# Earlier start of the first attention units: split operands of q re-laid in regC, and the hand-over from the QK projection to attention reordered on GpSimd and ScalarE

A Trainium2 kernel in raw Bass, reviewed for correctness before it was run.

## The reference

~~~python
import numpy as np
import jax
import jax.numpy as jnp
def _softmax(x, axis=-1):
    return jax.nn.softmax(x, axis=axis)
def _gelu(x):
    return jax.nn.gelu(x, approximate=True)
def _silu(x):
    return jax.nn.silu(x)
def _sigmoid(x):
    return jax.nn.sigmoid(x)
def _layernorm(x, axis=-1, eps=1e-05):
    m = jnp.mean(x, axis=axis, keepdims=True)
    v = jnp.var(x, axis=axis, keepdims=True)
    return (x - m) / jnp.sqrt(v + eps)
def _scatter_add(tgt, idx, src, axis=0):
    return tgt.at[idx].add(src)
def _segment_sum(src, seg, n):
    return jax.ops.segment_sum(src, seg, n)
kernel_name = 'mk_cond_resid_d4_seqx_r8_33adcc'
def setup_inputs(seed: int=0):
    np.random.seed(seed)
    _w = jnp.asarray
    def _rec_inputs():
        import jax
        import jax.numpy as jnp
        _rk = jax.random.key(seed)
        x = -7.109e-05 + 0.9999 * jax.random.normal(jax.random.fold_in(_rk, 1), (64, 32, 512), jnp.float32)
        _lenS = 32 - jax.random.randint(jax.random.fold_in(_rk, 7), (64,), 0, max(1, 32 // 4) + 1, jnp.int32)
        _lenS2 = 32 - jax.random.randint(jax.random.fold_in(_rk, 8), (64,), 0, max(1, 32 // 4) + 1, jnp.int32)
        itok_B_0_15 = jax.random.randint(jax.random.fold_in(_rk, 11), (64,), 0, 16, jnp.int32)
        itok_B_6_15 = jax.random.randint(jax.random.fold_in(_rk, 12), (64,), 6, 16, jnp.int32)
        itok_Bx16_0_63 = jax.random.randint(jax.random.fold_in(_rk, 13), (64, 16), 0, 64, jnp.int32)
        itok_B_207_1644 = jax.random.randint(jax.random.fold_in(_rk, 14), (64,), 207, 1645, jnp.int32)
        return (x, itok_B_0_15, itok_B_6_15, itok_Bx16_0_63, itok_B_207_1644)
    x, itok_B_0_15, itok_B_6_15, itok_Bx16_0_63, itok_B_207_1644 = _rec_inputs()
    def _L0_cond_setup():
        import jax, jax.numpy as jnp
        import numpy as np
        B, C, T = (64, 32, 512)
        S, D = (16, 32)
        key = jax.random.key(seed)
        k1, k2, k3 = jax.random.split(key, 3)
        x = jax.random.normal(k1, (B, C, T), dtype=jnp.float32)
        condition = jax.random.randint(k2, (B,), 0, S, dtype=jnp.int64)
        bound = float(np.sqrt(6.0 / C))
        weights = jax.random.uniform(k3, (S, C, D), dtype=jnp.float32, minval=-bound, maxval=bound)
        return {'x': x, 'condition': condition, 'weights': weights}
    _L0_cond_all = _L0_cond_setup()
    _L0_cond_in = {k: v for k, v in _L0_cond_all.items() if k in ('weights',)}
    del _L0_cond_all
    def _L1_cond_setup():
        import jax, jax.numpy as jnp
        import numpy as np
        B, S, D_IN, D_OUT = (4, 256, 512, 512)
        RANK, MAX_LORAS = (16, 32)
        key = jax.random.key(seed)
        ks = jax.random.split(key, 6)
        x = jax.random.normal(ks[0], (B, S, D_IN), dtype=jnp.float32)
        adapter_ids = jax.random.randint(ks[1], (B,), 0, MAX_LORAS)
        base_weight = jax.random.normal(ks[2], (D_OUT, D_IN), dtype=jnp.float32) * D_IN ** (-0.5)
        base_bias = jax.random.normal(ks[3], (D_OUT,), dtype=jnp.float32) * 0.01
        lora_A_w = jax.random.normal(ks[4], (MAX_LORAS, RANK, D_IN), dtype=jnp.float32) * D_IN ** (-0.5)
        lora_B_w = jax.random.normal(ks[5], (MAX_LORAS, D_OUT, RANK), dtype=jnp.float32) * RANK ** (-0.5)
        return {'x': x, 'adapter_ids': adapter_ids, 'base_weight': base_weight, 'base_bias': base_bias, 'lora_A_w': lora_A_w, 'lora_B_w': lora_B_w}
    _L1_cond_all = _L1_cond_setup()
    _L1_cond_in = {k: v for k, v in _L1_cond_all.items() if k in ('base_weight', 'base_bias', 'lora_A_w', 'lora_B_w')}
    del _L1_cond_all
    def _L2_cond_setup():
        import jax, jax.numpy as jnp
        import numpy as np
        B, S, HID = (4, 128, 512)
        D, HQ, HK = (128, 32, 8)
        PAGES, PSIZE, NPP = (64, 32, 16)
        THETA = 10000.0
        EPS = 1e-06
        SCALE = 1.0 / float(np.sqrt(D))
        def _rmsnorm(t, w):
            var = jnp.mean(t * t, axis=-1, keepdims=True)
            return t * jax.lax.rsqrt(var + EPS) * w
        def _rope(t, pos):
            inv_freq = 1.0 / THETA ** (jnp.arange(0, D, 2, dtype=jnp.float32) / D)
            freqs = pos[..., None].astype(jnp.float32) * inv_freq
            cos = jnp.cos(freqs)[:, :, None, :]
            sin = jnp.sin(freqs)[:, :, None, :]
            t1, t2 = (t[..., :D // 2], t[..., D // 2:])
            return jnp.concatenate([t1 * cos - t2 * sin, t2 * cos + t1 * sin], axis=-1)
        key = jax.random.key(seed)
        ks = jax.random.split(key, 10)
        x = jax.random.normal(ks[0], (B, S, HID), jnp.float32)
        Wq = jax.random.normal(ks[1], (HQ * D, HID), jnp.float32) * 0.02
        Wk = jax.random.normal(ks[2], (HK * D, HID), jnp.float32) * 0.02
        Wv = jax.random.normal(ks[3], (HK * D, HID), jnp.float32) * 0.02
        Wo = jax.random.normal(ks[4], (HID, HQ * D), jnp.float32) * 0.02
        q_norm_w = jax.random.uniform(ks[5], (D,), jnp.float32)
        k_norm_w = jax.random.uniform(ks[6], (D,), jnp.float32)
        k_cache = jax.random.normal(ks[7], (PAGES, PSIZE, HK, D), jnp.float32)
        v_cache = jax.random.normal(ks[8], (PAGES, PSIZE, HK, D), jnp.float32)
        block_table = jnp.arange(B * NPP, dtype=jnp.int32).reshape(B, NPP)
        cache_seqlens = jax.random.randint(ks[9], (B,), 0, 475).astype(jnp.int32)
        return dict(x=x, Wq=Wq, Wk=Wk, Wv=Wv, Wo=Wo, q_norm_w=q_norm_w, k_norm_w=k_norm_w, k_cache=k_cache, v_cache=v_cache, block_table=block_table, cache_seqlens=cache_seqlens)
    _L2_cond_all = _L2_cond_setup()
    _L2_cond_in = {k: v for k, v in _L2_cond_all.items() if k in ('Wq', 'Wk', 'Wv', 'Wo', 'q_norm_w', 'k_norm_w', 'k_cache', 'v_cache')}
    del _L2_cond_all
    def _L3_cond_setup():
        import jax, jax.numpy as jnp
        import numpy as np
        NUM_CONDITIONS = 16
        IN_CH = 32
        OUT_CH = 32
        B = 64
        T = 512
        key = jax.random.key(seed)
        k_x, k_w, k_c = jax.random.split(key, 3)
        x = jax.random.normal(k_x, (B, IN_CH, T), dtype=jnp.float32)
        bound = float(np.sqrt(6.0 / IN_CH))
        weights = jax.random.uniform(k_w, (NUM_CONDITIONS, IN_CH, OUT_CH), dtype=jnp.float32, minval=-bound, maxval=bound)
        condition = jax.random.randint(k_c, (B,), 0, NUM_CONDITIONS, dtype=jnp.int64)
        return {'x': x, 'weights': weights, 'condition': condition}
    _L3_cond_all = _L3_cond_setup()
    _L3_cond_in = {k: v for k, v in _L3_cond_all.items() if k in ('weights',)}
    del _L3_cond_all
    return {'x': x, 'itok_B_0_15': itok_B_0_15, 'itok_B_6_15': itok_B_6_15, 'itok_Bx16_0_63': itok_Bx16_0_63, 'itok_B_207_1644': itok_B_207_1644, 'L0_cond_weights': _L0_cond_in['weights'], 'L1_cond_base_weight': _L1_cond_in['base_weight'], 'L1_cond_base_bias': _L1_cond_in['base_bias'], 'L1_cond_lora_A_w': _L1_cond_in['lora_A_w'], 'L1_cond_lora_B_w': _L1_cond_in['lora_B_w'], 'L2_cond_Wq': _L2_cond_in['Wq'], 'L2_cond_Wk': _L2_cond_in['Wk'], 'L2_cond_Wv': _L2_cond_in['Wv'], 'L2_cond_Wo': _L2_cond_in['Wo'], 'L2_cond_q_norm_w': _L2_cond_in['q_norm_w'], 'L2_cond_k_norm_w': _L2_cond_in['k_norm_w'], 'L2_cond_k_cache': _L2_cond_in['k_cache'], 'L2_cond_v_cache': _L2_cond_in['v_cache'], 'L3_cond_weights': _L3_cond_in['weights']}
def reference(x, itok_B_0_15, itok_B_6_15, itok_Bx16_0_63, itok_B_207_1644, L0_cond_weights, L1_cond_base_weight, L1_cond_base_bias, L1_cond_lora_A_w, L1_cond_lora_B_w, L2_cond_Wq, L2_cond_Wk, L2_cond_Wv, L2_cond_Wo, L2_cond_q_norm_w, L2_cond_k_norm_w, L2_cond_k_cache, L2_cond_v_cache, L3_cond_weights):
    import jax
    import jax.numpy as jnp
    def _L0_cond_ref(x, condition, weights):
        import jax, jax.numpy as jnp
        import numpy as np
        B, C, T = (64, 32, 512)
        S, D = (16, 32)
        W = weights[condition]
        return jnp.einsum('bct,bcd->bdt', x, W)
    def _L1_cond_ref(x, adapter_ids, base_weight, base_bias, lora_A_w, lora_B_w):
        import jax, jax.numpy as jnp
        import numpy as np
        B, S, D_IN, D_OUT = (4, 256, 512, 512)
        RANK, MAX_LORAS = (16, 32)
        result = jnp.einsum('bsd,od->bso', x, base_weight) + base_bias
        A = lora_A_w[adapter_ids]
        Bw = lora_B_w[adapter_ids]
        h = jnp.einsum('bsd,brd->bsr', x, A)
        lora_out = jnp.einsum('bsr,bor->bso', h, Bw)
        result = result + lora_out
        return result.astype(x.dtype)
    def _L2_cond_ref(x, Wq, Wk, Wv, Wo, q_norm_w, k_norm_w, k_cache, v_cache, block_table, cache_seqlens):
        import jax, jax.numpy as jnp
        import numpy as np
        B, S, HID = (4, 128, 512)
        D, HQ, HK = (128, 32, 8)
        PAGES, PSIZE, NPP = (64, 32, 16)
        THETA = 10000.0
        EPS = 1e-06
        SCALE = 1.0 / float(np.sqrt(D))
        def _rmsnorm(t, w):
            var = jnp.mean(t * t, axis=-1, keepdims=True)
            return t * jax.lax.rsqrt(var + EPS) * w
        def _rope(t, pos):
            inv_freq = 1.0 / THETA ** (jnp.arange(0, D, 2, dtype=jnp.float32) / D)
            freqs = pos[..., None].astype(jnp.float32) * inv_freq
            cos = jnp.cos(freqs)[:, :, None, :]
            sin = jnp.sin(freqs)[:, :, None, :]
            t1, t2 = (t[..., :D // 2], t[..., D // 2:])
            return jnp.concatenate([t1 * cos - t2 * sin, t2 * cos + t1 * sin], axis=-1)
        bsz, seqlen, _ = x.shape
        q = jnp.einsum('bsd,ed->bse', x, Wq).reshape(bsz, seqlen, HQ, D)
        k = jnp.einsum('bsd,ed->bse', x, Wk).reshape(bsz, seqlen, HK, D)
        v = jnp.einsum('bsd,ed->bse', x, Wv).reshape(bsz, seqlen, HK, D)
        q = _rmsnorm(q, q_norm_w)
        k = _rmsnorm(k, k_norm_w)
        pos = cache_seqlens[:, None] + jnp.arange(seqlen)[None, :]
        q = _rope(q, pos)
        k = _rope(k, pos)
        L = NPP * PSIZE
        kc = k_cache[block_table].reshape(bsz, L, HK, D)
        vc = v_cache[block_table].reshape(bsz, L, HK, D)
        k_all = jnp.concatenate([kc, k], axis=1)
        v_all = jnp.concatenate([vc, v], axis=1)
        valid_c = jnp.arange(L)[None, :] < cache_seqlens[:, None]
        valid = jnp.concatenate([valid_c, jnp.ones((bsz, seqlen), dtype=bool)], axis=1)
        rep = HQ // HK
        k_all = jnp.repeat(k_all, rep, axis=2)
        v_all = jnp.repeat(v_all, rep, axis=2)
        scores = jnp.einsum('bqhd,bkhd->bhqk', q, k_all) * SCALE
        scores = jnp.where(valid[:, None, None, :], scores, -1e+30)
        probs = jax.nn.softmax(scores, axis=-1)
        o = jnp.einsum('bhqk,bkhd->bqhd', probs, v_all)
        o = o.reshape(bsz, seqlen, HQ * D)
        return jnp.einsum('bse,de->bsd', o, Wo)
    def _L3_cond_ref(x, weights, condition):
        import jax, jax.numpy as jnp
        import numpy as np
        NUM_CONDITIONS = 16
        IN_CH = 32
        OUT_CH = 32
        B = 64
        T = 512
        W = weights[condition]
        return jnp.einsum('bct,bcd->bdt', x, W)
    x = x + _L0_cond_ref(x, itok_B_0_15, L0_cond_weights)
    x = x + _L1_cond_ref(x, itok_B_6_15, L1_cond_base_weight, L1_cond_base_bias, L1_cond_lora_A_w, L1_cond_lora_B_w)
    x = x + _L2_cond_ref(x, L2_cond_Wq, L2_cond_Wk, L2_cond_Wv, L2_cond_Wo, L2_cond_q_norm_w, L2_cond_k_norm_w, L2_cond_k_cache, L2_cond_v_cache, itok_Bx16_0_63, itok_B_207_1644)
    x = x + _L3_cond_ref(x, L3_cond_weights, itok_B_0_15)
    return x
_drawn_inputs = setup_inputs
def setup_inputs(seed=0):
    import zlib
    import numpy as np
    out = dict(_drawn_inputs(seed))
    spreads = {}
    factors = {'L1_cond_base_bias': 8.0,
     'L2_cond_Wq': 4.15,
     'L2_cond_Wk': 8.0,
     'L2_cond_Wv': 8.0,
     'L2_cond_q_norm_w': 7.211,
     'L2_cond_k_norm_w': 8.0,
     'L2_cond_k_cache': 4.24}
    for name, (base, spread) in spreads.items():
        noise = np.random.default_rng([zlib.crc32(name.encode()), seed]).standard_normal(out[name].shape)
        drawn = base * np.exp(spread * noise) if base else spread * noise
        out[name] = jnp.asarray(drawn.astype(out[name].dtype))
    for name, factor in factors.items():
        out[name] = (out[name] * factor).astype(out[name].dtype)
    return out
~~~

## The kernel before

This version passed the check below.

Parts that the change does not touch are left out, as marked.

~~~python
from contextlib import ExitStack
import concourse.bass as bass
import numpy as np
from concourse import mybir
F32 = mybir.dt.float32
F32R = mybir.dt.float32r
I32 = mybir.dt.int32
ALU = mybir.AluOpType
ACT = mybir.ActivationFunctionType
B, C, T = 64, 32, 512
D, HQ, HK = 128, 32, 8
REP = HQ // HK
PAGES, PSIZE, NPP = 64, 32, 16
L = NPP * PSIZE
RANK, LORAS = 16, 32
CONDS = 16
P = 128
BT = P // C
NT = B // BT
HC = T // P
KW = (NPP + 1) * PSIZE
QKB = HQ // 4 + HK // 4
VB = HK // 4
UG = BT * HK
NU = B * HK
SPLIT_AT = 5
SPLIT_LAG = 4
FIRST_AT = {8: 0, 13: 1}
LAG = 3
ROT = 24
H2 = HQ // 2
WO_AT = {UG - 2: 0, UG - 1: 2, 0: 4, 1: 6, 2: 8, 3: 11, 4: 14, 5: H2}
LOW = 11
WO_SPLIT = 8
SCALE = 1.0 / float(np.sqrt(D))
EPS = 1e-6
NEG = -1e30
TWO_PI = 2.0 * np.pi
C1 = 6.28125
C2 = float(np.float32(1.93500518798828125e-3))
C3 = float(np.float32(TWO_PI - 6.28125 - 1.93500518798828125e-3))
ROUND = 1.5 * 2.0 ** 23
PI_IN = float(np.nextafter(np.float32(np.pi), np.float32(0)))
def ge(eng, sem, val):
    if not isinstance(val, int) or val > 0:
        eng.wait_ge(sem, val)
def build(nc, x, cond_row, id_row, bt_row, idx_pages, seq_tok, seq_all, w0, w3, wb, bias,
          lora_a, lora_b, wqk, wv, wo, qn, kn, kT_cache, v_cache, ident_c, iota_c, row_c, invf_c,
          hmask_c, out):
    ctx = ExitStack()
    with ctx:
        def sb(name, shape, dt=F32):
            return ctx.enter_context(nc.sbuf_tensor(name, shape, dt))
        def rounded(name, region_at, offset, n):
            return nc.alloc_sbuf_tensor_at(name, [P, n], F32R, offset=region_at + 4 * offset)
        def sem(name):
            return ctx.enter_context(nc.semaphore(name))
        qkT_d = nc.dram_tensor("qkT_d", (B, D, QKB, P), F32, kind="Internal").ap()
        v_d = nc.dram_tensor("v_d", (REP, NT * P, VB, D), F32, kind="Internal").ap()
        oT_d = nc.dram_tensor("oT_d", (NT, D, BT, T), F32, kind="Internal").ap()
        x2_d = nc.dram_tensor("x2_d", (NT, P, T), F32, kind="Internal").ap()
        atA = -(-nc.sbuf_base // 32) * 32
        regA = sb("regA", [P, HQ * T])
        x2T_hi, x2T_lo = (rounded(f"x2T_{part}", atA, i * HC * NT * P, HC * NT * P)[:, :].rearrange("p (c n) -> p c n", c=HC)
                          for i, part in enumerate(("hi", "lo")))
        WSZ = H2 * T
        wo_hi, wo_lo = (rounded(f"wo_{part}", atA, i * WSZ, WSZ)[:, :] for i, part in enumerate(("hi", "lo")))
        wo_raw = regA[:, WSZ:2 * WSZ]
        KSZ, VSZ, OSZ = (NPP + 1) * HK * PSIZE, 4 * HK * D, VB * D
        KV = KSZ + VSZ + OSZ
        atK = -(-nc.sbuf_base // 32) * 32
        regK = sb("regK", [P, 2 * KV])
        k_sb = [regK[:, i * KV:i * KV + KSZ].rearrange("p (s h t) -> p s h t", s=NPP + 1, h=HK) for i in range(2)]
        v_sb = [regK[:, i * KV + KSZ:i * KV + KSZ + VSZ].rearrange("p (k n) -> p k n", k=4) for i in range(2)]
        vo_sb = [regK[:, i * KV + KSZ + VSZ:(i + 1) * KV] for i in range(2)]
        wo3_raw = regK[:, 0:WSZ]
        wo3_lo = rounded("wo3_lo", atK, 0, WSZ)[:, :]
        o3_raw = [regK[:, KV + i * H2 * P:KV + (i + 1) * H2 * P] for i in range(2)]
        o3_parts = [rounded(f"o3_{part}", atK, KV + (2 + i) * H2 * P, H2 * P)[:, :] for i, part in enumerate(("hi", "lo"))]
        tabs = regK[:, KV:KV + 4 * NT * D].rearrange("p (k t d) -> p k t d", k=4, t=NT)
        at = [0]
        def inK(n):
            at[0] += n
            assert at[0] <= 2 * KV
            return regK[:, at[0] - n:at[0]]
        x2_sb = [inK(T) for _ in range(4)]
        wb_lo = rounded("wb_lo", atK, at[0], HC * T)[:, :]
        wb_sb = inK(HC * T)
        x_sb = [inK(T) for _ in range(4)]
        x1_sb = [inK(T) for _ in range(4)]
        x1T_sb = [inK(T) for _ in range(4)]
        bd0 = [inK(P) for _ in range(4)]
        a4 = [inK(BT * HC * RANK).rearrange("p (c n) -> p c n", c=HC) for _ in range(4)]
        b4 = [inK(T) for _ in range(4)]
        hT = [inK(P) for _ in range(4)]
        w0_sb = inK(CONDS * C).rearrange("p (k d) -> p k d", k=CONDS)
        la_sb = inK(LORAS * HC * RANK).rearrange("p (k n) -> p k n", k=LORAS)
        CSZ = 27 * T + KW
        atC = -(-nc.sbuf_base // 32) * 32
        regC = sb("regC", [P, CSZ])
        at[0] = 0
        def inC(n):
            at[0] += n
            assert at[0] <= CSZ
            return regC[:, at[0] - n:at[0]]
        def parts(name, n):
            at[0] += n
            assert at[0] <= CSZ
            return rounded(name, atC, at[0] - n, n)[:, :]
        w_hi = [parts(f"w_hi{i}", HC * T) for i in range(2)]
        w_raw = [regC[:, at[0] + i * HC * T:at[0] + (i + 1) * HC * T] for i in range(2)]
        w_lo = [parts(f"w_lo{i}", HC * T) for i in range(2)]
        t12 = [inC(T) for _ in range(4)]
        t1_sb = [t12[i].rearrange("p (h d) -> p h d", h=4) for i in range(2)]
        t2_sb = [t12[2 + i].rearrange("p (h d) -> p h d", h=4) for i in range(2)]
        trig = [regC[:, 4 * HC * T + i * NT * (D // 2):4 * HC * T + (i + 1) * NT * (D // 2)] for i in range(2)]
        wb_hi = rounded("wb_hi", atC, 4 * HC * T, HC * T)[:, :]
        qr_sb = [inC(T) for _ in range(4)]
        x1T_hi, x1T_lo = ([rounded(f"x1T_{part}{i}", atC, at[0] - 2 * T + (2 * k + i) * T, T)[:, :] for i in range(2)]
                          for k, part in enumerate(("hi", "lo")))
        st_sb = [inC(T) for _ in range(2)]
        sq_sb = inC(T)
        qn_sb = qr_sb[0].rearrange("p (k d) -> p k d", k=4)[:, 0:2, :]
        hmask = qr_sb[0][0:BT * RANK, 2 * P:3 * P]
        invf, seqi = qr_sb[0][:, 3 * P:3 * P + D // 2], qr_sb[0][:, 3 * P + D // 2:4 * P].bitcast(I32)
        idxi = qr_sb[1][:, 0:B * 4].bitcast(I32)
        at[0] = 0
        q_sb = [inC(HK * P) for _ in range(2)]
        oT_hi = parts("oT_hi", H2 * P)
        k_hi, k_lo, q_hi, q_lo = zip(*([parts(f"{name}{i}", n) for name, n in (("k_hi", KW), ("k_lo", KW), ("q_hi", P), ("q_lo", P))]
                                       for i in range(2)))
        o_st = inC(T)
        x2r = inC(T)
        po_sb = [inC(P) for _ in range(2)]
        p_next = [inC(KW) for _ in range(3)]
        pT_sb = [inC(L) for _ in range(2)]
        pTo_sb = inC(4 * P)
        oT_lo = parts("oT_lo", H2 * P)
        at[0] = 27 * T
        p_sb = [inC(KW)] + p_next
        o3_hi, o3_lo = ((y, x) for x, y in zip((oT_hi, oT_lo), o3_parts))
        xy = [o_st, x2r]
        ones = sb("ones", [P, P])
        mask = [sb(f"mask{i}", [P, KW]) for i in range(2)]
        ident = sb("ident", [P, P])
        iota = sb("iota", [P, L])
        rowc = sb("rowc", [P, 1])
        seqt = sb("seqt", [P, NT], I32)
        pos = sb("pos", [P, NT])
        seqf = sb("seqf", [P, B])
        HD = D // 2
        ang, turns, red = (regK[:, KV + (i + 4) * NT * HD:KV + (i + 5) * NT * HD] for i in range(3))
        idx_all = sb("idx_all", [P, (B + 1) * 4], I32)
        idx = [sb(f"idx{i}", [P, 4], I32) for i in range(4)]
        cond = sb("cond", [1, B], I32)
        ids = sb("ids", [1, B], I32)
        btab = sb("btab", [1, B * NPP], I32)
        w3_sb = sb("w3_sb", [P, CONDS, C])
        bd3 = [pT_sb[i][:, 0:P] for i in range(2)]
        ss = sb("ss", [P, 4, 4])
        sd = sb("sd", [P, 4, 4])
        rstd = sb("rstd", [P, 4, 4])
        epsc = sb("epsc", [P, 1])
        nmx = sb("nmx", [P, 4])
        rs = sb("rs", [P, 4])
        rinv = sb("rinv", [P, 4])
        hold = sb("hold", [P, 4])
        S = [ctx.enter_context(nc.psum_tensor(f"S{i}", [P, 1024], F32)) for i in range(2)]
        bank4 = [ctx.enter_context(nc.psum_tensor(f"bank{i}", [P, 512], F32)) for i in range(4, 8)]
        bank = [S[0][:, 0:512], S[0][:, 512:1024], S[1][:, 0:512], S[1][:, 512:1024]] + [b[:, :] for b in bank4]
        pT, oP, yP = bank[4:6], bank[6], bank[7]
        S0 = 512 - 9 * PSIZE
        scores = [S[i][:, S0:S0 + KW] for i in range(2)]
        s_ids, s_const, s_late = sem("s_ids"), sem("s_const"), sem("s_late")
        s_w0, s_la, s_wb, s_bias = sem("s_w0"), sem("s_la"), sem("s_wb"), sem("s_bias")
        s_wbhi, s_wblo = sem("s_wbhi"), sem("s_wblo")
        s_x1hi, s_x1lo = sem("s_x1hi"), sem("s_x1lo")
        s_bin = [sem(f"s_bin{j}") for j in range(4)]
        s_xin = [sem(f"s_xin{j}") for j in range(4)]
        s_ones, s_zero, s_zero3 = sem("s_ones"), sem("s_zero"), sem("s_zero3")
        s_pick = [sem(f"s_pick{j}") for j in range(4)]
        s_pick0 = [sem(f"s_pick0{j}") for j in range(4)]
        s_mm0, s_x1, s_tx1, s_x1T = sem("s_mm0"), sem("s_x1"), sem("s_tx1"), sem("s_x1T")
        s_hmm, s_hT, s_mm1, s_x2 = sem("s_hmm"), sem("s_hT"), sem("s_mm1"), sem("s_x2")
        s_tx2, s_x2T = sem("s_tx2"), sem("s_x2T")
        s_x2st = [sem(f"s_x2st{j}") for j in range(4)]
        s_ang, s_sin, s_tab, s_dve = sem("s_ang"), sem("s_sin"), sem("s_tab"), sem("s_dve")
        s_idx0 = sem("s_idx0")
        s_w, s_whi, s_wlo = sem("s_w"), sem("s_whi"), sem("s_wlo")
        s_x2lo = sem("s_x2lo")
        s_khi, s_klo = sem("s_khi"), sem("s_klo")
        s_vp, s_vc = sem("s_vp"), sem("s_vc")
        s_vst = [sem(f"s_vst{i}") for i in range(2)]
        s_pj, s_ss, s_sd, s_rstd = sem("s_pj"), sem("s_ss"), sem("s_sd"), sem("s_rstd")
        s_rot, s_qr, s_tq, s_qT = sem("s_rot"), sem("s_qr"), sem("s_tq"), sem("s_qT")
        s_qst = [sem(f"s_qst{i}") for i in range(2)]
        s_wo_in, s_wohi, s_wolo = sem("s_wo_in"), sem("s_wohi"), sem("s_wolo")
        s_idx = sem("s_idx")
        s_k = [sem(f"s_k{i}") for i in range(2)]
        s_v = [sem(f"s_v{i}") for i in range(2)]
        s_vs = [sem(f"s_vs{i}") for i in range(2)]
        s_qhi, s_qp = sem("s_qhi"), sem("s_qp")
        s_mask, s_qk, s_mx, s_exp, s_ri, s_p = (sem(f"s_{x}") for x in ("mask", "qk", "mx", "exp", "ri", "p"))
        s_ta, s_tb, s_evA, s_evB = sem("s_ta"), sem("s_tb"), sem("s_evA"), sem("s_evB")
        s_pv, s_po = sem("s_pv"), sem("s_po")
        s_ohi, s_oev, s_ost, s_ostst = sem("s_ohi"), sem("s_oev"), sem("s_ost"), sem("s_ostst")
        s_wo, s_x2r, s_x2y, s_x2yst = sem("s_wo"), sem("s_x2r"), sem("s_x2y"), sem("s_x2yst")
        s_o3 = [sem(f"s_o3{i}") for i in range(2)]
        s_xy = [sem(f"s_xy{i}") for i in range(2)]
        s_o3hi, s_o3lo, s_wo3, s_x3 = sem("s_o3hi"), sem("s_o3lo"), sem("s_wo3"), sem("s_x3")
        s_bd3 = [sem(f"s_bd3{i}") for i in range(2)]
        s_l3, s_out, s_outst = sem("s_l3"), sem("s_out"), sem("s_outst")
        LATE = 16 * 10
        KLOAD = 16 * (NPP + 2)
        block = ctx.enter_context(nc.Block())
        def tile(i, j):
            return i + j // 4, j % 4, i * 4 + j
        def k_low(engine, b, h, u, slots):
            lo, hi = (k[u % 2].rearrange("p (s t) -> p s t", t=PSIZE)[:, slots, :] for k in (k_lo, k_hi))
            return engine.tensor_tensor(lo, k_sb[b][:, slots, h, :], hi.bitcast(F32), ALU.subtract)
        @block.sync
        def _(sp):
            SP = [mybir.EngineType.SP]
# ... lines 224 to 379 left out
            turn_over(NT - 4, 0, True)
            turn_over(NT - 3, 1, False)
            for i in range(2):
                store_out(NT - 2 + i, i)
            sp.wait_ge(s_outst, 16 * NT)
        @block.gpsimd
        def _(pool):
            PL = [mybir.EngineType.Pool]
            pool.wait_ge(s_ids, 32)
            pool.wait_ge(s_la, 16)
            def pick(i, j):
                ge(pool, s_hmm, i * 4 - 3 + j)
                _, rows = nc.values_load_multi_w_load_instructions(
                    ids[0:1, bass.ds(i * 16 + 4 * j, BT)], engines=PL, min_val=0, max_val=LORAS - 1)
                for b in range(BT):
                    nc.gpsimd.tensor_copy(a4[j][:, :, b * RANK:(b + 1) * RANK],
                                          la_sb[:, bass.ds(rows[b], 1), :].rearrange("p a (c r) -> p (a c) r", c=HC))\
                        .then_inc(s_pick[j], 1)
            for j in range(4):
                pick(0, j)
            with pool.Fori(1, NT // 4) as i:
                for j in range(4):
                    pick(i, j)
            pool.wait_ge(s_x2T, NT)
            for j in range(4):
                pool.wait_ge(s_x2st[j], 16 * (NT // 4))
            def next_idx(b, k):
                nc.gpsimd.tensor_copy(idx[k][:], idx_all[:, bass.ds(b * 4, 4)]).then_inc(s_idx, 1)
            def gather_v(k, par, m):
                nc.gpsimd.indirect_dma_start(
                    out=v_sb[par][:, m, :], out_offset=None, in_=v_cache,
                    in_offset=bass.IndirectOffsetOnAxis(ap=idx[k][:, m:m + 1], axis=0)).then_inc(s_v[par], 16)
            nc.gpsimd.memset(ones[:], 1.0).then_inc(s_ones, 1)
            pool.wait_ge(s_ones, 5)
            pool.wait_ge(s_idx0, 1)
            next_idx(0, 0)
            next_idx(1, 1)
            next_idx(2, 2)
            pool.wait_ge(s_idx, 2)
            for m in range(4):
                gather_v(0, 0, m)
            def add_halves(e, t):
                pool.wait_ge(s_rot, e * NT + t + 1)
                ge(pool, s_tq, e * NT + t - 3)
                qv = qr_sb[t % 4].rearrange("p (h d) -> p h d", h=4)
                for lo, hi in ((0, HD), (HD, 0)):
                    nc.gpsimd.tensor_tensor(qv[:, :, lo:lo + HD], t1_sb[t % 2][:, :, lo:lo + HD],
                                            t2_sb[t % 2][:, :, hi:hi + HD], ALU.add).then_inc(s_qr, 1)
            for t in range(NT):
                add_halves(0, t)
            with pool.Fori(1, QKB - 1) as e:
                for t in range(NT):
                    add_halves(e, t)
            def split_q(n, u, pair):
                b, h = u // HK % 2, u % HK
                if h == 0:
                    pool.wait_ge(s_k[b], pair * KLOAD + KLOAD)
                ge(pool, s_qk, n - 1)
                q = q_sb[b][:, h * P:(h + 1) * P]
                nc.gpsimd.tensor_tensor(q_hi[u % 2], q, ones[:], ALU.mult).then_inc(s_qhi, 1)
                pool.wait_ge(s_qhi, n + 1)
                nc.gpsimd.tensor_tensor(q_lo[u % 2], q, q_hi[u % 2].bitcast(F32), ALU.subtract)
                pool.wait_ge(s_khi, n + 1)
                k_low(nc.gpsimd, b, h, u, slice(LOW, NPP + 1)).then_inc(s_qp, 1)
            def step(g, u):
                n = g * UG + u
                fixed = isinstance(n, int)
                if not (fixed and n + 4 >= NU):
                    split_q(n + 4, u + 4, g * 2 + (u + 4) // (2 * HK))
                k, m = (u - 10) // HK, (u - 10) % HK
                if m < 4 and not (fixed and not 2 <= g * BT + k + 2 < B):
                    if m == 0:
                        b = g * BT + (k + 2)
                        pool.wait_ge(s_idx, b + 1)
                        pool.wait_ge(s_po, g * (2 * BT) + 2 * (k + 1))
                        next_idx(b + 1, (k + 3) % 4)
                    gather_v((k + 2) % 4, k % 2, m)
            for t in range(NT):
                add_halves(QKB - 1, t)
                if t == NT - 4:
                    split_q(0, 0, 0)
            split_q(1, 1, 0)
            pool.wait_ge(s_tq, QKB * NT)
            nc.gpsimd.memset(pTo_sb, 0.0).then_inc(s_ones, 1)
            for u in range(2, 4):
                split_q(u, u, 0)
            for m in range(4):
                gather_v(1, 1, m)
            for u in range(ROT):
                step(0, u)
            with pool.Fori(0, NT - 1) as g:
                for u in range(ROT, UG):
                    step(g, u)
                for u in range(ROT):
                    step(g + 1, u)
            for u in range(ROT, UG):
                step(NT - 1, u)
            pool.wait_ge(s_po, NU // 4)
            for i in range(2):
                nc.gpsimd.memset(bd3[i], 0.0).then_inc(s_zero3, 1)
        @block.scalar
        def _(act):
            def pick(dst, table, tile, done):
                _, cs = nc.values_load_multi_w_load_instructions(
                    cond[0:1, bass.ds(tile * BT, BT)], engines=[mybir.EngineType.Activation], min_val=0, max_val=CONDS - 1)
                for b in range(BT):
                    at = slice(b * C, (b + 1) * C)
                    nc.scalar.copy(dst[at, at], table[at, bass.ds(cs[b], 1), :].rearrange("p a d -> p (a d)")).then_inc(done, 1)
            def x1_turned(i, j):
                i, j, t = tile(i, j)
                act.wait_ge(s_tx1, t + 1)
                nc.scalar.copy(x1T_sb[j], bank[4]).then_inc(s_x1T, 1)
                act.wait_ge(s_x1T, t + 1)
                nc.scalar.copy(x1T_hi[j % 2], x1T_sb[j]).then_inc(s_x1hi, 1)
            def pick0(i, j):
                i, j, t = tile(i, j)
                pick(bd0[j], w0_sb, t, s_pick0[j])
            def x2_turned(i, j):
                i, j, t = tile(i, j)
                act.wait_ge(s_tx2, t + 1)
                nc.scalar.copy(x2T_hi[:, :, bass.ds(t * P, P)],
                               bank[6 + j % 2].rearrange("p (c n) -> p c n", c=HC)).then_inc(s_x2T, 1)
                act.dma_start(x2_d[bass.ds(t, 1)].rearrange("a p n -> p (a n)"), x2_sb[j]).then_inc(s_x2st[j], 16)
            def split_w(block, k, c):
                if c == 0:
                    act.wait_ge(s_w, 16 * block + 16)
                at = slice(c * T, (c + 1) * T)
                nc.scalar.copy(w_hi[k][:, at], w_raw[k][:, at]).then_inc(s_whi, 1)
            def round1a(i, first, last):
                for j in range(4):
                    if not (last and j == 3):
                        x1_turned(i, j + 1)
                    if not last:
                        pick0(i, j + 4)
                    if not (first and j == 0):
                        x2_turned(i, j - 1)
                    if last:
                        for c in range(2):
                            split_w(j // 2, j // 2, j % 2 * 2 + c)
            for dst, src in ((ident[:], ident_c), (hmask, hmask_c)):
                act.dma_start(dst, src).then_inc(s_const, 16)
            act.wait_ge(s_ids, 32)
            act.wait_ge(s_w0, 16)
            act.wait_ge(s_zero, 4)
            for j in range(4):
                pick0(0, j)
            x1_turned(0, 0)
            act.wait_ge(s_wb, 16)
            for c in range(HC):
                nc.scalar.copy(wb_hi[:, c * T:(c + 1) * T], wb_sb[:, c * T:(c + 1) * T]).then_inc(s_wbhi, 1)
            round1a(0, True, False)
            with act.Fori(1, NT // 4 - 1) as i:
                round1a(i, False, False)
            round1a(NT // 4 - 1, False, True)
            x2_turned(NT // 4 - 1, 3)
            for j in range(VB):
                for t in range(NT):
                    u = j * NT + t
                    act.wait_ge(s_vp, u + 1)
                    ge(act, s_vst[t % 2], 16 * (u // 2))
                    nc.scalar.copy(st_sb[t % 2], bank[t % 4]).then_inc(s_vc, 1)
                    if j == 1 and 0 <= t - SPLIT_AT < HC:
                        split_w(VB, 0, t - SPLIT_AT)
                if j == 0:
                    for k in range(2):
                        act.wait_ge(s_ang, k + 1)
                        nc.scalar.activation(trig[k], trig[k], ACT.Sin).then_inc(s_sin, 1)
            def squares(e, t):
                act.wait_ge(s_pj, e * NT + t + 1)
                for h in range(4):
# ... lines 550 to 552 left out
                act.wait_ge(s_ss, e * NT + t + 1)
                nc.scalar.activation(sd[:, t % 4, :], ss[:, t % 4, :], ACT.Sqrt, bias=epsc[:], scale=1.0 / D).then_inc(s_sd, 1)
            def evac(e, t):
                act.wait_ge(s_tq, e * NT + t + 1)
                ge(act, s_qst[t % 2], e * 128 + 16 * (t // 2))
                nc.scalar.copy(st_sb[t % 2].rearrange("p (b h s) -> p h b s", b=BT, h=4),
                               bank[4 + t % 2].rearrange("p (h b s) -> p h b s", h=4, b=BT)).then_inc(s_qT, 1)
            def ahead(e, t):
                return (e, t + LAG) if t + LAG < NT else (e + 1, t + LAG - NT)
            for j in range(2):
                act.wait_ge(s_vst[j], 16 * VB * NT // 2)
            act.wait_ge(s_tab, 1)
            for t in range(LAG):
                squares(0, t)
            def block_qk(e, k):
                for t in range(NT):
                    squares(*ahead(e, t))
                    evac(e, t)
                    if 0 <= t - SPLIT_AT < HC:
                        split_w(e + (VB + 1), 1 - k, t - SPLIT_AT)
            block_qk(0, 0)
            with act.Fori(0, QKB // 2 - 1) as ee:
                block_qk(ee * 2 + 1, 1)
                block_qk(ee * 2 + 2, 0)
            def split_k(n, u, pair):
                b, h = u // HK % 2, u % HK
                if h == 0:
                    act.wait_ge(s_k[b], pair * KLOAD + KLOAD)
                ge(act, s_qk, n - 1)
                nc.scalar.copy(k_hi[u % 2].rearrange("p (s t) -> p s t", t=PSIZE), k_sb[b][:, :, h, :]).then_inc(s_khi, 1)
            def exps(n, u):
                act.wait_ge(s_mx, n + 1)
                p = p_sb[u % 4]
                nc.scalar.activation(p, p, ACT.Exp, bias=nmx[:, u % 4:u % 4 + 1],
                                     scale=-1.0, accum_out=rs[:, u % 4:u % 4 + 1]).then_inc(s_exp, 1)
            def out_heads(g, u):
                q = (u - 4) // 4
                act.wait_ge(s_po, g * HK + (q + 1))
                if q % 2 == 0:
                    if q == 0:
                        ge(act, s_wo, g)
                    b = q // 2
                    nc.scalar.copy(oT_hi.rearrange("p (r n) -> p r n", n=P)[:, :, b * C:(b + 1) * C],
                                   oP.rearrange("p (r s) -> p r s", s=C)).then_inc(s_ohi, 1)
                else:
                    ge(act, s_ostst, g * (16 * BT) + 16 * (q // 2))
                    nc.scalar.copy(o_st, oP).then_inc(s_ost, 1)
            def split_wo(half, h, raw):
                if h == 0:
                    act.wait_ge(s_wo_in, 16 * half + 16)
                at = slice(h * T, (h + 1) * T)
                nc.scalar.copy(wo_hi[:, at], raw[:, at]).then_inc(s_wohi, 1)
            def step(g, u):
                n = g * UG + u
                fixed = isinstance(n, int)
                if not (fixed and n + 4 >= NU):
                    split_k(n + 4, u + 4, g * 2 + (u + 4) // (2 * HK))
                if u % 4 == 0:
                    if not (fixed and n + 2 >= NU):
                        exps(n + 2, u + 2)
                    if not (fixed and n == 0):
                        out_heads(g, u)
                act.wait_ge(s_ta, n + 1)
                ge(act, s_pv, n - 1)
                nc.scalar.copy(pT_sb[u % 2], pT[u % 2]).then_inc(s_evA, 1)
                if u % 4 == 3:
                    act.wait_ge(s_tb, g * HK + (u // 4 + 1))
                    ge(act, s_po, g * HK + u // 4)
                    for r in range(4):
                        rows = slice(r * C, (r + 1) * C)
                        last = nc.scalar.copy(pTo_sb[rows, r * P:(r + 1) * P], pT[0][rows, 0:P])
                    last.then_inc(s_evB, 1)
                if u % 4 and not (fixed and n + 2 >= NU):
                    exps(n + 2, u + 2)
            for t in range(NT):
                if t + LAG < NT:
                    squares(QKB - 1, t + LAG)
                if t in FIRST_AT:
                    split_k(FIRST_AT[t], FIRST_AT[t], 0)
                evac(QKB - 1, t)
            for u in range(2):
                exps(u, u)
                split_k(u + 2, u + 2, 0)
            act.wait_ge(s_ones, 6)
            for u in range(ROT):
                step(0, u)
                if 0 <= u - WO_SPLIT < H2:
                    split_wo(0, u - WO_SPLIT, wo_raw)
            with act.Fori(0, NT - 1) as g:
                for u in range(ROT, UG):
                    step(g, u)
                for u in range(ROT):
                    step(g + 1, u)
            for u in range(ROT, UG):
                step(NT - 1, u)
            out_heads(NT - 1, UG)
            def high(g, i):
                act.wait_ge(s_o3[i], (g - i) * 8 + 16)
                ge(act, s_wo3, g - 1)
                nc.scalar.copy(o3_hi[i].rearrange("p (r b s) -> p b r s", b=BT, s=C),
                               o3_raw[i].rearrange("p (b r s) -> p b r s", b=BT, s=C)).then_inc(s_o3hi, 1)
                ge(act, s_l3, g - 1)
                pick(bd3[i], w3_sb, g, s_bd3[i])
            act.wait_ge(s_late, LATE)
            act.wait_ge(s_zero3, 2)
            high(0, 0)
            act.wait_ge(s_wo, NT)
            for h in range(H2):
                split_wo(1, h, wo3_raw)
            high(1, 1)
            with act.Fori(1, NT // 2) as gg:
                for i in range(2):
                    high(gg * 2 + i, i)
        @block.vector
        def _(dve):
            chain = [0]
            def link(ins):
                chain[0] += 1
                ins.then_inc(s_dve, 1)
                dve.wait_ge(s_dve, chain[0])
            def add0(i, j):
                i, j, t = tile(i, j)
                dve.wait_ge(s_mm0, t + 1)
                nc.vector.tensor_tensor(x1_sb[j], bank[j % 2], x_sb[j], ALU.add).then_inc(s_x1, 1)
            def x1_low(i, j):
                i, j, t = tile(i, j)
                dve.wait_ge(s_x1hi, t + 1)
                nc.vector.tensor_tensor(x1T_lo[j % 2], x1T_sb[j], x1T_hi[j % 2].bitcast(F32), ALU.subtract).then_inc(s_x1lo, 1)
            def own_rank(i, j):
                i, j, t = tile(i, j)
                dve.wait_ge(s_hmm, t + 1)
                nc.vector.tensor_tensor(hT[j][0:BT * RANK, :], bank[5][0:BT * RANK, 0:P], hmask, ALU.mult).then_inc(s_hT, 1)
            def add1(i, j):
                i, j, t = tile(i, j)
                dve.wait_ge(s_mm1, t + 1)
                ge(dve, s_x2st[j], i * 16)
                nc.vector.tensor_tensor(x2_sb[j], bank[2 + j % 2], x1_sb[j], ALU.add).then_inc(s_x2, 1)
            def x2_low(i, j):
                i, j, t = tile(i, j)
                at = bass.ds(t * P, P)
                dve.wait_ge(s_x2T, t + 1)
                nc.vector.tensor_tensor(x2T_lo[:, :, at], bank[6 + j % 2].rearrange("p (c n) -> p c n", c=HC),
                                        x2T_hi[:, :, at].bitcast(F32), ALU.subtract).then_inc(s_x2lo, 1)
            def split_w(block, k, c):
                dve.wait_ge(s_whi, block * HC + (c + 1))
                at = slice(c * T, (c + 1) * T)
                nc.vector.tensor_tensor(w_lo[k][:, at], w_raw[k][:, at], w_hi[k][:, at].bitcast(F32), ALU.subtract)\
                    .then_inc(s_wlo, 1)
            for j in range(4):
                nc.vector.memset(bd0[j], 0.0).then_inc(s_zero, 1)
                nc.vector.memset(hT[j][BT * RANK:BT * RANK + 1, :], 1.0).then_inc(s_ones, 1)
            def round1a(i, first, last):
                for j in range(4):
                    if not (last and j >= 2):
                        add0(i, j + 2)
                    own_rank(i, j)
                    if not (last and j == 3):
                        x1_low(i, j + 1)
                    if not (first and j == 0):
                        x2_low(i, j - 1)
                    if last:
                        for c in range(2):
                            split_w(j // 2, j // 2, j % 2 * 2 + c)
                    add1(i, j)
            for j in range(2):
# ... lines 718 to 747 left out
            for i in range(2):
                nc.vector.memset(mask[i][:, L:KW], 0.0)
            nc.vector.tensor_copy(seqf[:], seqi)
            nc.vector.memset(idx_all[:, B * 4:], 0.0)
# ... lines 752 to 774 left out
            def block_qk(e, buf, table):
                for t in range(NT):
                    rotate(e, t, table)
                    if buf is None and t == NT - 4:
                        make_mask(0, 0)
                        split_k(0, 0)
                    if 0 <= t - SPLIT_AT - SPLIT_LAG < HC and buf is not None:
                        split_w(e + (VB + 1), 1 - buf, t - SPLIT_AT - SPLIT_LAG)
            def make_mask(b, par):
                nc.vector.tensor_scalar(mask[par][:, 0:L], iota[:], seqf[:, bass.ds(b, 1)], NEG, ALU.is_ge, ALU.mult)\
                    .then_inc(s_mask, 1)
            def split_k(n, u):
                b, h = u // HK % 2, u % HK
                dve.wait_ge(s_khi, n + 1)
# ... lines 789 to 800 left out
            def normalise(n, u):
                dve.wait_ge(s_ri, n + 1)
                p, j = p_sb[u % 4], u % 4
                nc.vector.tensor_scalar(po_sb[u // 4 % 2][:, j * C:(j + 1) * C], p[:, L:KW], rinv[:, j:j + 1], None, ALU.mult)
                nc.vector.tensor_scalar(p[:, 0:L], p[:, 0:L], rinv[:, j:j + 1], None, ALU.mult).then_inc(s_p, 1)
            def out_low(g, b):
# ... lines 807 to 819 left out
            def step(g, u, before):
# ... lines 821 to 830 left out
                if not (fixed and n + 4 >= NU):
                    split_k(n + 4, u + 4)
                if u % HK == 4:
                    out_low(g, u // HK)
# ... lines 835 to 842 left out
            block_qk(HK + 1, None, 1)
            split_k(1, 1)
            for u in range(2):
                masked_max(u, u, 0)
                split_k(u + 2, u + 2)
            inverse(0, 0)
            normalise(0, 0)
# ... lines 850 to 891 left out
        def _(pe):
# ... lines 893 to 932 left out
            def round1a(i, first, last):
                for j in range(4):
# ... lines 935 to 941 left out
                    own_adapters(i, j)
            pe.wait_ge(s_ones, 4)
            mix0(0, 0)
            mix0(0, 1)
# ... lines 946 to 986 left out
            def score(n, u):
                pe.wait_ge(s_klo, n + 1)
                pe.wait_ge(s_qp, n + 1)
                ge(pe, s_mx, n - 1)
                halves = (slice(0, 9 * PSIZE), slice(9 * PSIZE, KW))
                for m, (q, k) in enumerate(((q_hi, k_hi), (q_hi, k_lo), (q_lo, k_hi))):
                    for at in halves:
                        last = nc.tensor.matmul(scores[u % 2][:, at], q[u % 2], k[u % 2][:, at],
# ... lines 995 to 1095 left out
def kernel(x, itok_B_0_15, itok_B_6_15, itok_Bx16_0_63, itok_B_207_1644, L0_cond_weights, L1_cond_base_weight,
# ... lines 1097 to 1106 left out
    arrays = {
# ... lines 1108 to 1114 left out
        "w0": np.tile(np.asarray(L0_cond_weights).transpose(1, 0, 2), (BT, 1, 1)),
        "w3": np.tile(np.asarray(L3_cond_weights).transpose(1, 0, 2), (BT, 1, 1)),
# ... lines 1117 to 1128 left out
        "iota_c": np.tile(np.arange(L, dtype=np.float32), (P, 1)),
        "row_c": (np.arange(P) % C).astype(np.float32).reshape(P, 1),
        "invf_c": np.tile((1.0 / 10000.0 ** (np.arange(0, D, 2) / D)).astype(np.float32), (P, 1)),
# ... lines 1132 to 1135 left out
    aps = {k: nc.dram_tensor(k, v.shape, mybir.dt.from_np(v.dtype), kind="ExternalInput").ap() for k, v in arrays.items()}
    aps["out"] = nc.dram_tensor("out", (NT, P, T), F32, kind="ExternalOutput").ap()
# ... lines 1138 to 1141 left out
~~~

## The change

The change overlaps the tail of the last QK projection block with the first attention units. The second pair of split q operands moves to fresh words at the end of `regC`, so GpSimd can run `split_q(1, 1, 0)` before its last `add_halves`, and units 2 and 3 before the wait on all transposes. ScalarE takes `exps(0, 0)` and `split_k(2, 2, 0)` ahead of the last `evac`, and waits for the zeroed `pTo_sb` only at unit 3, where it is first written. The V gathers of batch 1 are spread over steps 2 to 5, the places the steady loop uses.

~~~diff
--- before.py
+++ after.py
@@ -94,9 +94,9 @@
         b4 = [inK(T) for _ in range(4)]
         hT = [inK(P) for _ in range(4)]
         w0_sb = inK(CONDS * C).rearrange("p (k d) -> p k d", k=CONDS)
         la_sb = inK(LORAS * HC * RANK).rearrange("p (k n) -> p k n", k=LORAS)
-        CSZ = 27 * T + KW
+        CSZ = 27 * T + KW + 2 * P
         atC = -(-nc.sbuf_base // 32) * 32
         regC = sb("regC", [P, CSZ])
         at[0] = 0
         def inC(n):
@@ -126,10 +126,10 @@
         idxi = qr_sb[1][:, 0:B * 4].bitcast(I32)
         at[0] = 0
         q_sb = [inC(HK * P) for _ in range(2)]
         oT_hi = parts("oT_hi", H2 * P)
-        k_hi, k_lo, q_hi, q_lo = zip(*([parts(f"{name}{i}", n) for name, n in (("k_hi", KW), ("k_lo", KW), ("q_hi", P), ("q_lo", P))]
-                                       for i in range(2)))
+        q_hi, q_lo = [parts("q_hi0", P)], [parts("q_lo0", P)]
+        k_hi, k_lo = zip(*([parts(f"{name}{i}", KW) for name in ("k_hi", "k_lo")] for i in range(2)))
         o_st = inC(T)
         x2r = inC(T)
         po_sb = [inC(P) for _ in range(2)]
         p_next = [inC(KW) for _ in range(3)]
@@ -137,8 +137,10 @@
         pTo_sb = inC(4 * P)
         oT_lo = parts("oT_lo", H2 * P)
         at[0] = 27 * T
         p_sb = [inC(KW)] + p_next
+        q_hi.append(parts("q_hi1", P))
+        q_lo.append(parts("q_lo1", P))
         o3_hi, o3_lo = ((y, x) for x, y in zip((oT_hi, oT_lo), o3_parts))
         xy = [o_st, x2r]
         ones = sb("ones", [P, P])
         mask = [sb(f"mask{i}", [P, KW]) for i in range(2)]
@@ -455,19 +457,19 @@
                         next_idx(b + 1, (k + 3) % 4)
                     gather_v((k + 2) % 4, k % 2, m)
             for t in range(NT):
                 add_halves(QKB - 1, t)
-                if t == NT - 4:
-                    split_q(0, 0, 0)
-            split_q(1, 1, 0)
+                if t in (NT - 4, NT - 2):
+                    u = (t - (NT - 4)) // 2
+                    split_q(u, u, 0)
+            for u in range(2, 4):
+                split_q(u, u, 0)
             pool.wait_ge(s_tq, QKB * NT)
             nc.gpsimd.memset(pTo_sb, 0.0).then_inc(s_ones, 1)
-            for u in range(2, 4):
-                split_q(u, u, 0)
-            for m in range(4):
-                gather_v(1, 1, m)
             for u in range(ROT):
                 step(0, u)
+                if 2 <= u < 6:
+                    gather_v(1, 1, u - 2)
             with pool.Fori(0, NT - 1) as g:
                 for u in range(ROT, UG):
                     step(g, u)
                 for u in range(ROT):
@@ -628,14 +630,17 @@
                 if t + LAG < NT:
                     squares(QKB - 1, t + LAG)
                 if t in FIRST_AT:
                     split_k(FIRST_AT[t], FIRST_AT[t], 0)
+                if t == NT - 1:
+                    exps(0, 0)
+                    split_k(2, 2, 0)
                 evac(QKB - 1, t)
-            for u in range(2):
-                exps(u, u)
-                split_k(u + 2, u + 2, 0)
-            act.wait_ge(s_ones, 6)
+            exps(1, 1)
+            split_k(3, 3, 0)
             for u in range(ROT):
+                if u == 3:
+                    act.wait_ge(s_ones, 6)
                 step(0, u)
                 if 0 <= u - WO_SPLIT < H2:
                     split_wo(0, u - WO_SPLIT, wo_raw)
             with act.Fori(0, NT - 1) as g:
~~~

## The check

The check is the build for the chip, then a run in the instruction-level simulator with its race detector on. The run must end, and the outputs must be finite and agree with the reference within bounds. The ways it can end:

A. it passes
B. a data race: two accesses to the same memory (SBUF, PSUM or DRAM) that nothing orders, a PSUM bank conflict among them
C. a semaphore race: a wait that different increments can meet, or an increment or clear that is not ordered with a wait and can change what the wait sees
D. deadlock or hang: instructions wait on each other for ever, whether the build finds the cycle, the simulator stops, or the run times out
E. NaN or inf turns up in an output or on the way
F. wrong values: finite, but they differ from the reference by more than the check allows
G. a read of memory that was never written or still holds another tile's data, or an access out of bounds
H. the build refuses the kernel: no space, an operand or instruction that the hardware rules do not allow, or a check of the builder such as low-precision accumulation
I. the chip stops the program with an error

## The review, before the run

**Layout.** In words, the attention view of `regC` is now:
- `q_hi0`/`q_lo0` 4096–4352, `k_hi0` to 4896, `k_lo0` to 5440, `k_hi1` to 5984, `k_lo1` to 6528
- `o_st` to 7040, `x2r` to 7552, `po_sb` to 7808, `p_next` to 9440
- `pT_sb` to 10464, `pTo_sb` to 10976, `oT_lo` to 13024
- `p_sb[0]` 13824–14368, `q_hi1`/`q_lo1` to 14624, which equals `CSZ` exactly

Tensor names stay unique. SBUF comes to about 209.7 KB per partition by my sum. The Trainium skill's SBUF page gives about 208 KiB usable (212,992 bytes), so some 3 KB remain.

**Early `split_q(1)` against the last projections.** `q_hi1`/`q_lo1` lie in words no earlier phase uses. The Pool half of `k_lo1` (slots 11–16) is words 6336–6528, inside `w_lo1` (6144–8192), which block 9 still reads. `pool.wait_ge(s_khi, n + 1)` asks for 2. ScalarE gives that at t=13, after `squares(9, 15)` at t=12 waited `s_pj` ≥ 160. All projections are then done. Safe.

**`split_q(0)`.** Its words are in `w_lo0`, last read by block 8. Pool has seen `s_rot` for block 9. Safe.

**`p_sb[1]`, 7808–8352.** It overlaps `w_lo1` and `t1_sb[0]` (8192–8704), whose last reader is `add_halves(9, 14)`. `split_q(1)` follows it on Pool, and `s_qp`=2 → `score(1)` → `s_qk`=2 → `masked_max(1)`. `add_halves(9, 15)` reads only `t1_sb[1]` and `t2_sb[1]`, which `p_sb[1]` does not touch.

**`p_sb[2]`, `p_sb[3]`.** They reach `t1_sb[1]` and `t2_sb[0]`. Scores 2 and 3 need `split_q(2)` and `split_q(3)`, which follow `add_halves(9, 15)`. Safe.

**PSUM of `score(1)`.** `S[1]` is banks 2 and 3, still read by `rotate(9, 14)` and `rotate(9, 15)`. `s_qp` ≥ 2 no longer covers `rotate(9, 15)`. `pe.wait_ge(s_klo, n + 1)` does: VectorE's `split_k(1, 1)` comes after `block_qk(HK + 1, None, 1)`.

**`pT_sb` without the old `s_ones` wait.** Words 9440–10464 cover most of `t2_sb` and part of `qr_sb[0]`. ScalarE's last `evac` waits `s_tq` ≥ 160, so the last transpose and the Pool adds feeding it are done.

**`pTo_sb`.** The memset still follows `pool.wait_ge(s_tq, QKB * NT)`. `s_ones` counts 4 + 1 + 1 = 6. The first write is in step 3, behind `act.wait_ge(s_ones, 6)`.

**Gathers of batch 1.** In `step(0, 2..5)`, k is −1 and the fixed test skips batch 1, so each m is issued once. `v_sb[1]` overlays `tabs`, but the `s_tq` wait comes earlier on Pool. `idx[1]` was already covered by `s_idx` ≥ 2. The last gather waits at most for `s_qk` ≥ 8, before unit 8 needs its V.

**`oT_lo` against `st_sb`.** The new overlap is a subset of the old one.

**Deadlock.** At t=15, `exps(0, 0)` needs `s_mx` 1, hence `score(0)`, which needs `s_klo` 1 and `s_qp` 1, both from t=12. VectorE reaches `masked_max(0)` after `split_k(1, 1)`, which needs `s_khi` 2 from t=13. `split_k(2)` gives `s_khi` 3, releasing VectorE and Pool. `add_halves(9, 15)` precedes `split_q(2)`, so the last transpose and `evac` proceed. `exps(1, 1)` needs `score(1)`, with `s_qp` 2 and `s_klo` 2 already given. Pool's `split_q(3)` gets `s_khi` 4, then memsets. Nothing before unit 3 needs that memset.

**Least trust.** `exps(0, 0)` now stands before `evac(9, 15)`. If TensorE's omitted code waited for `s_qT` = 160 before `score(0)`, this would be a cycle. The separate `p_sb[0]` argues against it: those words are only needed if `score(0)` can finish before `add_halves(9, 15)`. The transposes up to (9, 15) need only `evac(9, 13)`.

**Numerics.** The arithmetic is unchanged. `q_hi1` and `q_lo1` are fully written before they are read.

A 80%, B 7%, C 1%, D 7%, E 1%, F 1%, G 1%, H 2%, I 0%.
Forecast: A

## The result

The version passed the check.

## An earlier try

An earlier version of this change failed with a data race:

~~~text
RaceCondition: Single-core race (core 0)
WRITE(q_hi1_73) without proper synchronization with prior op READ(w_lo1_60) which is PE instruction #3334, but this WRITE is only synchronized with PE instructions through #3328.
Prior Instruction I-13940 :  PE Matmult out=[dt.float32@S1_set+512:[[1024, 128], [1, 512]]] in=[dt.float32r@w_lo1_60_set:[[2048, 128], [1, 512]], dt.float32r@x2T_hi_49_set+1920:[[8192, 128], [1, 128]]] start_tensor_calc=False stop_tensor_calc=False tile_size=(128, 128) tile_position=(0, 0) 
Current Instruction I-5322 :  PL TensorTensor out=[dt.float32r@q_hi1_73_set:[[128, 128], [1, 128]]] in=[dt.float32@regC_set+128:[[14368, 128], [1, 128]], dt.float32@ones_set:[[128, 128], [1, 128]]] op=AluOpType.mult  update:S[s_qhi]++1
~~~

From that version to this one:

~~~diff
--- before.py
+++ after.py
@@ -89,19 +89,19 @@
         x_sb = [inK(T) for _ in range(4)]
         x1_sb = [inK(T) for _ in range(4)]
         x1T_sb = [inK(T) for _ in range(4)]
         bd0 = [inK(P) for _ in range(4)]
         a4 = [inK(BT * HC * RANK).rearrange("p (c n) -> p c n", c=HC) for _ in range(4)]
         b4 = [inK(T) for _ in range(4)]
         hT = [inK(P) for _ in range(4)]
         w0_sb = inK(CONDS * C).rearrange("p (k d) -> p k d", k=CONDS)
         la_sb = inK(LORAS * HC * RANK).rearrange("p (k n) -> p k n", k=LORAS)
-        CSZ = 27 * T + KW
+        CSZ = 27 * T + KW + 2 * P
         atC = -(-nc.sbuf_base // 32) * 32
         regC = sb("regC", [P, CSZ])
         at[0] = 0
         def inC(n):
             at[0] += n
             assert at[0] <= CSZ
             return regC[:, at[0] - n:at[0]]
         def parts(name, n):
             at[0] += n
@@ -121,29 +121,31 @@
         st_sb = [inC(T) for _ in range(2)]
         sq_sb = inC(T)
         qn_sb = qr_sb[0].rearrange("p (k d) -> p k d", k=4)[:, 0:2, :]
         hmask = qr_sb[0][0:BT * RANK, 2 * P:3 * P]
         invf, seqi = qr_sb[0][:, 3 * P:3 * P + D // 2], qr_sb[0][:, 3 * P + D // 2:4 * P].bitcast(I32)
         idxi = qr_sb[1][:, 0:B * 4].bitcast(I32)
         at[0] = 0
         q_sb = [inC(HK * P) for _ in range(2)]
         oT_hi = parts("oT_hi", H2 * P)
-        k_hi, k_lo, q_hi, q_lo = zip(*([parts(f"{name}{i}", n) for name, n in (("k_hi", KW), ("k_lo", KW), ("q_hi", P), ("q_lo", P))]
-                                       for i in range(2)))
+        q_hi, q_lo = [parts("q_hi0", P)], [parts("q_lo0", P)]
+        k_hi, k_lo = zip(*([parts(f"{name}{i}", KW) for name in ("k_hi", "k_lo")] for i in range(2)))
         o_st = inC(T)
         x2r = inC(T)
         po_sb = [inC(P) for _ in range(2)]
         p_next = [inC(KW) for _ in range(3)]
         pT_sb = [inC(L) for _ in range(2)]
         pTo_sb = inC(4 * P)
         oT_lo = parts("oT_lo", H2 * P)
         at[0] = 27 * T
         p_sb = [inC(KW)] + p_next
+        q_hi.append(parts("q_hi1", P))
+        q_lo.append(parts("q_lo1", P))
         o3_hi, o3_lo = ((y, x) for x, y in zip((oT_hi, oT_lo), o3_parts))
         xy = [o_st, x2r]
         ones = sb("ones", [P, P])
         mask = [sb(f"mask{i}", [P, KW]) for i in range(2)]
         ident = sb("ident", [P, P])
         iota = sb("iota", [P, L])
         rowc = sb("rowc", [P, 1])
         seqt = sb("seqt", [P, NT], I32)
         pos = sb("pos", [P, NT])
~~~

## Which parts matter

Each of these was run through the same check:

- the change without its part at lines 98 to 98 (from `CSZ = 27 * T + KW`) of the kernel before: was refused by the build ("AssertionError:  /   line 1143, in kernel: build(nc, **aps) /   line 141, in build: q_hi.append(parts("q_hi1", P))")
- the change without its part at lines 632 to 638 (from `evac(QKB - 1, t)`) of the kernel before: passed the check

## Why

**`q_hi1` against the last projection matmuls.** The earlier try decides this place. It had the same reordering but kept the old layout.

There, `q_hi1` was words 6528–6656 of `regC`, inside `w_lo1` (6144–8192). The report names exactly that pair. The read is a matmul with `x2T_hi_49_set+1920`, and 1920 / 128 gives t = 15. It reads the first 512 words of `w_lo1`, which contain 6528–6656. The write reads `regC_set+128`, which is `q_sb[0]` at h = 1, so it is `split_q(1, 1, 0)`.

That call follows `add_halves(9, 14)`, which waits `s_rot` ≥ 9·16 + 14 + 1 = 159. This covers the projections only up to t = 14. The two q writes in `split_q` stand before `pool.wait_ge(s_khi, n + 1)`, and `ge(pool, s_qk, n - 1)` is no wait at n = 1. Before the change, `add_halves(9, 15)` came first, so `s_rot` had reached 160.

The fix is to move the words, not to add a wait. `q_hi.append(parts("q_hi1", P))` now takes 14368–14496 and `q_lo1` ends at 14624. No earlier phase has those words.

The growth of `CSZ` carries this. With that part left out, the build stopped on an AssertionError in the `q_hi.append(parts("q_hi1", P))` line, because 14368 + 128 exceeds the old size.

**`k_lo1`, still inside `w_lo1`.** Pool writes slots 11–16, words 6336–6528, which lie in the chunk that the t = 15 matmul reads. Here `pool.wait_ge(s_khi, n + 1)` does come first and asks for 2. ScalarE gives the second increment at t = 13. One trip earlier, `squares(9, 15)` waited `s_pj` ≥ 9·16 + 15 + 1 = 160, so all projections were complete. Changing `FIRST_AT` to issue unit 1 at t = 11 would lose that order (not run).

**`score(1)` in banks 2 and 3.** Pool's `s_qp` = 2 no longer proves that VectorE has finished with bank 3. `pe.wait_ge(s_klo, n + 1)` still does, since VectorE's `split_k(1, 1)` stands after `block_qk(HK + 1, None, 1)`.

**`pTo_sb`.** The increments of `s_ones` are 4 for `hT`, 1 for `ones` and 1 for `pTo_sb`. The wait for 6 now stands before `step(0, 3)`, the first step with u % 4 == 3 and so ScalarE's first write of `pTo_sb`. Asking only at u = 4 would leave that write to an indirect order: `exps(4, 4)` at the end of `step(0, 2)` waits for `s_mx` ≥ 5 and so for `score(4)`, which waits for `s_qp` ≥ 5 from `split_q(4)`, and Pool issues that after the memset (not run).

**Progress.** On Pool, `add_halves(9, 15)` stands before `split_q(2)` and `split_q(3)`. On ScalarE, `evac(9, 15)` stands before `split_k(3, 3, 0)`. Suppose `split_q(3)` were put ahead of `add_halves(9, 15)`. Pool would then stand in `split_q(3)` at `ge(pool, s_qk, n - 1)`, for `s_qk` ≥ 2 from `score(1, 1)`, which TensorE issues only after the last transpose, and that needs Pool's last add (not run).

**ScalarE's part.** The run without the change's ScalarE hunk also passed. Correctness therefore does not need `exps(0, 0)` before `evac(9, 15)`, nor the later `s_ones` wait. Both orders passed the check.

**Not settled.** No run isolates the spread gathers or the move of `split_q(2)` and `split_q(3)` before the `s_tq` wait. Their safety rests on the counts above and on the whole version passing. TensorE's order around `score(0)` lies in omitted lines; only the finished run shows there is no cycle. Whether any time is saved is not shown.

## On a chip

The pass shows that the accesses are ordered and the values agree in the simulator. It leaves open whether the chip rounds the float32r writes of `q_hi` and `k_hi` in the same way, and whether the earlier start saves time. Nothing shown settles either point.

## The review in hindsight

The forecast was right. The deciding step was comparing the new words with the old phase: `q_hi1`/`q_lo1` "lie in words no earlier phase uses", while the Pool half of `k_lo1` "is words 6336–6528, inside `w_lo1`". The first is what separates this version from the earlier try that raced. For the second, the review went on to the wait that guards it, `s_khi` ≥ 2, and traced that to `squares(9, 15)` and `s_pj` ≥ 160. It also saw that `s_qp` ≥ 2 no longer covers bank 3 and found `s_klo` in its place.

One step is weaker than it reads. "The transposes up to (9, 15) need only `evac(9, 13)`" is stated as fact, though TensorE's waits for the transposes are in lines left out. It was the natural reading of two alternating banks. The review did name the order of `exps(0, 0)` and `evac(9, 15)` as the place of least trust. The run that left out ScalarE's reordering passed as well, and so did the full version, so that worry is closed by runs rather than by a line of code.

## What to carry to other kernels

When an instruction is moved earlier, list every wait that used to stand before it and ask which old reader of its words each one covered. Here one trip of `add_halves` was the only thing that ordered `q_hi1` after the last matmul on `w_lo1`. Inside a helper, check the position of each write against its waits: in `split_q` the q writes come before the `s_khi` wait and the k write after it, so only the q words had to move. Where no wait is at hand, giving the early buffer words that no earlier phase uses removes the hazard against that earlier phase, at the price of a larger region; the buffer's own later reuse still has to be checked.
